# A change to a kernel

A Trainium2 kernel in Tile. Each change is traced through the code before it is run; then its result is given, and at the end why.

## The inputs

From the reference program:

~~~python
kernel_name = 'mk_conv_attn_hybrid_d4_conv_nhwc96_6cbbf9'
~~~

The reference program's inputs, by name, type and shape:

~~~text
x: float32 [4, 64, 64, 96]
L0_conv_W_in: float32 [384, 96]
L0_conv_conv_w: float32 [192, 192, 3, 3]
L0_conv_conv_b: float32 [192]
L0_conv_x_proj_w: float32 [38, 192]
L0_conv_dt_proj_w: float32 [192, 6]
L0_conv_dt_proj_b: float32 [192]
L0_conv_A_logs: float32 [192, 16]
L0_conv_Ds: float32 [192]
L0_conv_W_out: float32 [96, 192]
L1_conv_dw_kernel: float32 [3, 3, 1, 96]
L1_conv_dw_bias: float32 [96]
L1_conv_pw_kernel: float32 [1, 1, 96, 96]
L1_conv_pw_bias: float32 [96]
L1_conv_gamma: float32 [96]
L1_conv_beta: float32 [96]
L1_conv_moving_mean: float32 [96]
L1_conv_moving_var: float32 [96]
L2_attn_Wqkv: float32 [96, 288]
L2_attn_bqkv: float32 [288]
L2_attn_Wff: float32 [96, 96]
L2_attn_bff: float32 [96]
L2_ffn_W1: float32 [384, 96]
L2_ffn_b1: float32 [384]
L2_ffn_W2: float32 [96, 384]
L2_ffn_b2: float32 [96]
L3_attn_w1: float32 [192, 96]
L3_attn_bn1_gamma: float32 [192]
L3_attn_bn1_beta: float32 [192]
L3_attn_bn1_mean: float32 [192]
L3_attn_bn1_var: float32 [192]
L3_attn_r: float32 [192, 192]
L3_attn_i: float32 [192, 192]
L3_attn_rb: float32 [192]
L3_attn_ib: float32 [192]
L3_attn_w2: float32 [96, 192]
L3_attn_bn2_gamma: float32 [96]
L3_attn_bn2_beta: float32 [96]
L3_attn_bn2_mean: float32 [96]
L3_attn_bn2_var: float32 [96]
L3_ffn_W1: float32 [384, 96]
L3_ffn_b1: float32 [384]
L3_ffn_W2: float32 [96, 384]
L3_ffn_b2: float32 [96]
~~~

## The kernel

This version passes the check below. Parts that the changes do not touch are left out, as marked.

~~~python
from contextlib import ExitStack
from itertools import chain
import numpy as np
import concourse.bass as bass
import concourse.tile as tile
from concourse import mybir
from concourse._compat import with_exitstack
F32 = mybir.dt.float32
F16 = mybir.dt.float16
F8 = mybir.dt.float8e5
AF = mybir.ActivationFunctionType
ALU = mybir.AluOpType
PSUM = bass.MemoryType.PSUM
DRAM = bass.MemoryType.DRAM
NB = 4
HW = 64
L = HW * HW
C = 96
DI = 192
NS = 16
NG = DI // 8
RK = 6
BLK = 512
NBLK = L // BLK
RPB = BLK // HW
HID = 384
N1 = 64
# ... lines 28 to 34 left out
CH = 1024
NCH = L // CH
NEXT = "next"
LONG = "long"
class Region:
    def __init__(self, tc):
        self.tc, self.stack = tc, ExitStack()
    def sbuf(self, name):
        return self.stack.enter_context(self.tc.tile_pool(name=name, bufs=1, reuse_waits="tile"))
    def psum(self, name):
        return self.stack.enter_context(
            self.tc.tile_pool(name=name, bufs=1, space=PSUM, reuse_waits="tile")
# ... lines 47 to 50 left out
def layers(ctx: ExitStack, tc: tile.TileContext, a: dict, out):
    nc = tc.nc
    ca = ctx.enter_context(tc.tile_pool(name="a_const", bufs=1))
    cb = ctx.enter_context(tc.tile_pool(name="b_const", bufs=1))
    dr = ctx.enter_context(tc.tile_pool(name="dram", bufs=1, space=DRAM))
    ordered = [False]
    def const(name, shape, src, pool=None):
        t = (pool or ca).tile(shape, F32, tag=name, name=name)
        nc.sync.dma_start(t, src)
# ... lines 60 to 71 left out
    nc.vector.tensor_scalar(d4, d4, 4.0, None, ALU.mult)
    nc.scalar.activation(nega, nega, AF.Exp)
    nc.vector.tensor_scalar(nega, nega, -1.0, None, ALU.mult)
    num = ca.tile([128, 4], F32, tag="num", name="num")
    for k, v in enumerate((1.0, -1.0, 1e-5, 1.5)):
        nc.vector.memset(num[:, k : k + 1], v)
    def dram(name, shape):
        return [dr.tile(shape, F32, tag=f"{name}{b}", name=f"{name}{b}") for b in range(NB)]
    delta_s = [dram("delta_s", [DI, L]), dram("deltaT_s", [DI, L])]
    du_s = [dram("du_s", [DI, L]), dram("duT_s", [DI, L])]
    bc_s = [dram("bc_s", [2 * NS, L]), dram("bcT_s", [2 * NS, L])]
    y_s = [dram("y_s", [DI, L]), dram("yT_s", [DI, L])]
    y2_s = dram("y2_s", [DI, L])
    ud_s = dram("ud_s", [DI, L])
    sz_s = dram("sz_s", [DI, L])
    x1 = dram("x1", [C, L])
# ... lines 88 to 93 left out
    def store(dst, src):
        late.append((dst, src))
    def flush():
        for dst, src in late:
# ... lines 98 to 130 stand in the diff
    us, xps, xbs, szs = {}, {}, {}, {}
    def bank_taker(pool, n):
        free = list(range(n))
        def take(name, rows=C, cols=BLK, held=()):
            while not free:
                yield NEXT
                if held:
                    yield from settle(held)
            k = free.pop(0)
            t = pool.tile([128, BLK], F32, tag=f"bank{k}", name=name)
            return t[:rows, :cols], lambda: free.append(k)
        return take
    def settle(held):
        while held:
            cost, f, args = held.pop()
            yield cost
            f(*args)
    def until(ready):
        while not ready():
            yield NEXT
    def before_scans(b, wk, take, deep=1, more=0, prev=None):
        x = a["xT"][:, b * L : (b + 1) * L]
        xs_tag = "xs" if more else "ud"
        def count(stage):
            before = NBLK if prev is None else done[stage, prev]
            return done.get((stage, b), 0) + before - NBLK
        def project():
            stats = wk.tile([C, NBLK, 6], F32, tag="stats", name="stats")
            held = []
            for i in range(NBLK + 2):
                if i >= 2:
                    yield (0, 0, 0, 0.7)
                    nc.vector.bn_stats(stats[:, i - 2, :], held[i - 2])
# ... lines 164 to 169 stand in the diff
            nc.vector.bn_aggr(mv, stats.rearrange("p a b -> p (a b)"))
            gn = wk.tile([C, 4], F32, tag="gn", name="gn", bufs=2)
            pm, give = yield from take("pm", C, 1)
            nc.tensor.matmul(pm, lhsT=gavg, rhs=mv[:, 0:1], start=True, stop=True)
            yield NEXT
            yield (0.5, 0.3, 1, 0)
            nc.scalar.copy(gn[:, 2:3], pm)
            give()
            nc.gpsimd.tensor_tensor(gn[:, 3:4], mv[:, 0:1], gn[:, 2:3], ALU.subtract)
            nc.gpsimd.tensor_tensor(gn[:, 3:4], gn[:, 3:4], gn[:, 3:4], ALU.mult)
            nc.gpsimd.tensor_tensor(gn[:, 3:4], gn[:, 3:4], mv[:, 1:2], ALU.add)
# ... lines 181 to 184 left out
            nc.vector.tensor_scalar(gn[:, 3:4], pv, 1e-5, None, ALU.add)
# ... lines 186 to 193 left out
            nc.gpsimd.tensor_tensor(gn[:, 1:2], gn[:, 2:3], gn[:, 0:1], ALU.mult)
            nc.gpsimd.tensor_scalar(gn[:, 1:2], gn[:, 1:2], -1.0, None, ALU.mult)
            def load_x(i):
                _, lo, hi = rows_of(i)
                xb = wk.tile([C, RPB + 2, HW], F32, tag="xb", name="xb", bufs=2)
                nc.sync.dma_start(
                    xb[:, : hi - lo, :],
                    x[:, lo * HW : hi * HW].rearrange("p (r w) -> p r w", w=HW),
                )
                return xb
            nxt = load_x(0)
            for i in range(NBLK):
                yield from until(lambda: i - 2 < count("conv") and i - 2 < count("z"))
# ... lines 207 to 210 left out
                xb = xbs[b, i] = nxt
                nc.scalar.activation(
                    xb[:, :n, :], xb[:, :n, :], AF.Identity, scale=gn[:, 0:1], bias=gn[:, 1:2]
                )
                xp = xps[b, i] = wk.tile([C, 2, RPB + 2, HW], F32, tag="xp", name="xp", bufs=2)
                for c in range(2):
                    for ra, rb in ((0, 5), (5, n)):
                        p, give = yield from take("p_xp", C, (rb - ra) * HW)
# ... lines 219 to 224 left out
                        yield (0, 0.42, 0, 0)
                        nc.scalar.copy(xp[:, c, ra:rb, :], p.rearrange("p (r w) -> p r w", w=HW))
                        give()
# ... lines 228 to 233 stand in the diff
                yield from until(lambda: (b, i) in xbs and i - deep - more < count("gate"))
                yield NEXT
                r0, lo, hi = rows_of(i)
                xb = xbs.pop((b, i))
                sz = szs[b, i] = wk.tile([C, 2, BLK], F32, tag="sz", name="sz", bufs=deep + more)
                for c in range(2):
# ... lines 240 to 247 left out
                    nc.scalar.copy(sz[:, c, :], p)
                    give()
                done["z", b] = i + 1
        def convolve():
            for i in range(NBLK):
                yield from until(lambda: i < count("project"))
                r0, lo, hi = rows_of(i)
                xp = xps.pop((b, i))
                for oc in range(2):
                    p, give = yield from take("p_conv")
                    pr = p.rearrange("p (r w) -> p r w", w=HW)
                    todo = [(t, kc) for t in conv_taps() for kc in range(2)]
                    for k, ((ky, kx), kc) in enumerate(todo):
# ... lines 261 to 270 left out
                    if oc == 0:
                        yield from until(lambda: i - 2 - more < count("back"))
                        u = us[b, i] = wk.tile([C, 2, BLK], F32, tag="u", name="u", bufs=2 + more)
# ... lines 274 to 277 left out
                    nc.scalar.activation(
                        u[:, oc, :], p, AF.Identity, bias=conv_b[:, oc : oc + 1]
# ... lines 280 to 282 left out
        def k2(name, rows=C):
            return wk.tile([rows, BLK], F32, tag=name, name=name, bufs=2 * deep)
        soft = []
        def gates():
            for i in range(NBLK):
                yield from until(lambda: i < count("u") and i < count("z"))
                cols = slice(i * BLK, (i + 1) * BLK)
                u = us[b, i]
                sz = szs.pop((b, i))
                yield LONG
                flush()
                nc.scalar.activation(u, u, AF.Silu)
                nc.scalar.activation(sz, sz, AF.Silu)
                natural_exp()
# ... lines 297 to 303 stand in the diff
                    nc.scalar.mul(ud, u[:, c, :], d4[:, c : c + 1])
                    store(ud_s[b][c * C : (c + 1) * C, cols], ud)
                for c in range(2):
                    nc.tensor.matmul(
                        px, lhsT=xproj[:, c, :], rhs=u[:, c, :], start=(c == 0), stop=(c == 1)
# ... lines 309 to 315 stand in the diff
                give()
                store(bc_s[0][b][:, cols], xd[RK : RK + 2 * NS, :])
                for c in range(2):
                    rows = slice(c * C, (c + 1) * C)
                    p, give = yield from take("p_dt")
                    nc.tensor.matmul(p, lhsT=dt_w[:, rows], rhs=xd[:RK, :], start=True, stop=True)
                    yield from until(lambda: i - 1 < count("soft" + str(c)))
                    yield NEXT
                    yield (0, 1.35, 0, 0)
                    flush()
                    e, r, w, lg = k2("e"), k2("r"), k2("w"), k2("lg")
                    nc.scalar.activation(e, p, AF.Abs, bias=dt_b[:, c : c + 1])
                    nc.scalar.activation(r, p, AF.Relu, bias=dt_b[:, c : c + 1])
                    give()
                    yield (0, 1.3, 0, 0)
                    nc.scalar.activation(e, e, AF.Exp, scale=-1.0)
                    nc.scalar.activation(w, e, AF.Identity, bias=num[:C, 0:1])
                    yield (0, 1.35, 0, 0)
                    nc.scalar.activation(lg, w, AF.Ln)
                    nc.scalar.activation(w, w, AF.Identity, bias=num[:C, 1:2])
                    soft.append((e, r, w, lg, u[:, c, :]))
        def scan_inputs():
            for k in range(2 * NBLK):
                yield from until(lambda: soft)
                i, c = k // 2, k % 2
                rows, cols = slice(c * C, (c + 1) * C), slice(i * BLK, (i + 1) * BLK)
                e, r, w, lg, u = soft.pop(0)
                yield (0, 0, 1.25, 0)
                flush()
                done["back", b] = k // 2
                nc.gpsimd.tensor_tensor(w, w, e, ALU.subtract)
                yield (0, 0, 1.25, 0)
                nc.gpsimd.tensor_tensor(r, r, lg, ALU.add)
# ... lines 349 to 355 stand in the diff
                done["soft" + str(c), b] = i + 1
            yield NEXT
            flush()
# ... lines 359 to 420 stand in the diff
        flush()
        yield NEXT
    ident = const("ident", [128, 128], a["ident"], cb)
    mean_w = const("mean_w", [C, 32], a["mean_w"], cb)
    centre = const("centre", [C, C], a["centre"], cb)
# ... lines 426 to 430 left out
    tmp = setup.enter_context(tc.tile_pool(name="b_setup", bufs=4))
    tps = setup.enter_context(tc.tile_pool(name="b_setup_psum", bufs=1, space=PSUM))
    def scratch(name, shape):
        return tmp.tile(shape, F32, tag="w_tmp", name=name)
    def rsqrt(t, eps):
        nc.vector.tensor_scalar(t, t, eps, None, ALU.add)
# ... lines 437 to 442 left out
    for t in range(9):
        nc.vector.tensor_scalar(taps[:, t, :], pw, dw[:, t : t + 1], None, ALU.mult)
# ... lines 445 to 447 left out
    nc.vector.tensor_tensor(l1s[:, 0:1], l1s[:, 0:1], l1v[:, 2:3], ALU.mult)
    p = tps.tile([C, 1], F32, tag="p_dwb", name="p_dwb")
    nc.tensor.matmul(p, lhsT=pw, rhs=l1v[:, 0:1], start=True, stop=True)
    nc.vector.tensor_tensor(l1s[:, 1:2], p, l1v[:, 1:2], ALU.add)
    nc.vector.tensor_tensor(l1s[:, 1:2], l1s[:, 1:2], l1v[:, 4:5], ALU.subtract)
    nc.vector.tensor_tensor(l1s[:, 1:2], l1s[:, 1:2], l1s[:, 0:1], ALU.mult)
    nc.vector.tensor_tensor(l1s[:, 1:2], l1s[:, 1:2], l1v[:, 3:4], ALU.add)
# ... lines 455 to 460 left out
    def quantised(name, shape, src):
        t = scratch(name + "_f", shape)
        nc.sync.dma_start(t, src)
        q = cb.tile(shape, F8, tag=name, name=name)
# ... lines 465 to 470 left out
        for k, shape in (("b1", [128, 3]), ("b2", [C, 1])):
# ... lines 472 to 503 left out
    s2 = cb.tile([C, 2], F32, tag="s2", name="s2")
    nc.vector.tensor_copy(s2[:, 0:1], bn2[:, 3:4])
    rsqrt(s2[:, 0:1], 1e-5)
    nc.vector.tensor_tensor(s2[:, 0:1], s2[:, 0:1], bn2[:, 0:1], ALU.mult)
    nc.vector.tensor_tensor(s2[:, 1:2], bn2[:, 2:3], s2[:, 0:1], ALU.mult)
    nc.vector.tensor_tensor(s2[:, 1:2], bn2[:, 1:2], s2[:, 1:2], ALU.subtract)
    natural_exp()
    setup.close()
    def blk(i):
        return slice(i * BLK, (i + 1) * BLK)
    flip = [0]
    def evacuate(dst, src, relu=False):
        flip[0] ^= 1
        if ordered[0] or flip[0]:
            nc.scalar.activation(dst, src, AF.Relu if relu else AF.Copy)
        elif relu:
            nc.vector.tensor_scalar(dst, src, 0.0, None, ALU.max)
        else:
            nc.vector.tensor_copy(dst, src)
    def add_to(dst, src):
        (nc.gpsimd if ordered[0] else nc.vector).tensor_tensor(dst, dst, src, ALU.add)
    def rest(b, take, deep):
        outer = Region(tc)
        t = outer.sbuf(f"t{b}").tile([C, L], F32, tag="t", name="t")
        ready = {}
        def count(stage):
            return ready.get(stage, 0)
        def layer1(wk):
            x3 = x1[b].rearrange("p (r w) -> p r w", w=HW)
            def load(i):
                r0, lo, hi = rows_of(i)
                x = wk.tile([C, RPB + 2, HW], F32, tag="x", name="x", bufs=2)
                nc.sync.dma_start(x[:, : hi - lo, :], x3[:, lo:hi, :])
                return x
            nxt = load(0)
            yield NEXT
            held = []
            def finish(i, p, give):
                nc.scalar.activation(
                    t[:, blk(i)], p, AF.Identity, scale=l1s[:, 0:1], bias=l1s[:, 1:2]
# ... lines 544 to 546 left out
            for i in range(NBLK):
                r0, lo, hi = rows_of(i)
                x = nxt
                p, give = yield from take("p_l1", C, held=held)
# ... lines 551 to 557 stand in the diff
                    at = r0 + dy - lo
                    nc.tensor.matmul(
                        p3[:, ra:rb, ca_:cb_], lhsT=taps[:, ky * 3 + kx, :],
# ... lines 561 to 563 left out
                    if k == 2:
                        yield from settle(held)
                held.append(((0, 0.68, 0, 0), finish, (i, p, give)))
            yield NEXT
            yield from settle(held)
        def layernorm(wk, hold, dst, source, result, previous=None):
            def half_of(h):
                half = range(h * NBLK // 2, (h + 1) * NBLK // 2)
# ... lines 572 to 598 stand in the diff
                yield NEXT
                yield (0, 1.9, 0, 0)
                nc.scalar.activation(y, pv, AF.Ln, bias=num[:, 2:3])
                nc.scalar.activation(y, y, AF.Exp, scale=-0.5)
                nc.scalar.activation(w, y, AF.Square)
                yield NEXT
                yield (0, 0, 0, 0.7)
# ... lines 606 to 614 stand in the diff
                    nc.vector.tensor_tensor(dst[:, blk(i)], hold[:, blk(i)], pr, ALU.mult, **kept)
                    give()
                    ready[result] = i + 1
                held = []
                for i in half:
                    pr, give = yield from take("p_rstd", C, held=held)
                    yield (1, 0, 0, 0)
                    nc.tensor.matmul(pr, lhsT=pick[:, i - half[0], :], rhs=y, start=True, stop=True)
                    yield from settle(held)
                    held.append(((0, 0, 0, 0.7), scale, (i, pr, give)))
                yield NEXT
                yield from settle(held)
            return [half_of(0), half_of(1)]
        def attention(wk, ln):
            yield from until(lambda: count("ln_a") > 0)
            pg, give_g = yield from take("p_gram", C + 1, C + 1)
            before = None
            def gram(i, lt):
                for j in range(4):
                    nc.tensor.matmul(
                        pg, lhsT=lt[:, j, :], rhs=lt[:, j, :],
                        start=(i == 0 and j == 0), stop=(i == NBLK - 1 and j == 3),
                    )
            for i in range(NBLK):
                yield from until(lambda: count("ln_a") > i)
# ... lines 640 to 642 left out
                for j in range(4):
                    at = i * BLK + j * 128
                    nc.tensor.transpose(pt[:, j, :], ln[:C, at : at + 128], ident[:C, :C])
                if before is not None:
                    gram(*before)
                yield (0, 0.6, 0, 0)
                lt = wk.tile([128, 4, C + 1], F32, tag="lt", name="lt", bufs=2)
# ... lines 650 to 652 left out
                before = (i, lt)
            yield NEXT
            gram(*before)
            def small(name, rows, cols=C):
                return wk.tile([rows, cols], F32, tag="at", name=name, bufs=5)
# ... lines 658 to 686 left out
            bias = wk.tile([C, 1], F32, tag="at_bias", name="at_bias")
            nc.scalar.activation(bias, p, AF.Identity, bias=bff)
            give()
            def add(i, p, give):
                nc.vector.scalar_tensor_tensor(
                    t[:, blk(i)], p, bias, t[:, blk(i)], ALU.add, ALU.add
                )
                give()
                ready["t2"] = i + 1
            held = []
            for i in range(NBLK):
                p, give = yield from take("p_att", C, held=held)
                yield (1, 0, 0, 0)
                nc.tensor.matmul(p, lhsT=m, rhs=ln[:C, blk(i)], start=True, stop=True)
                yield from settle(held)
                held.append(((0, 0, 0, 0.7), add, (i, p, give)))
            yield NEXT
            yield from settle(held)
        def feed_forward(wk, weights, q, source, result, write=None):
# ... lines 706 to 708 left out
            def first():
                for i in range(NBLK):
                    yield from until(lambda: count(source) > i and count(result) > i - 2)
                    y = wk.tile([128, 3, BLK], F16, tag="y16", name="y16", bufs=2)
                    held = []
                    def out_of(j, p, give):
                        nc.scalar.copy(y[:, j, :], p)
                        give()
                        nc.scalar.activation(
                            y[:, j, :], y[:, j, :], AF.Relu, bias=b1[:, j : j + 1]
                        )
                    for j in range(3):
                        p, give = yield from take("p_f1", 128, held=held)
                        yield (0.3, 0, 0, 0)
                        nc.tensor.matmul(
                            p, lhsT=w1[:, j * 128 : (j + 1) * 128], rhs=q[:, blk(i)],
                            start=True, stop=True,
                        )
                        yield from settle(held)
                        held.append(((0, 1.2, 0, 0), out_of, (j, p, give)))
                    yield from settle(held)
                    yield (0, 0, 1.8, 0)
                    h = wk.tile([128, 3, BLK], F8, tag="h8", name="h8", bufs=2)
                    engine.tensor_copy(h, y, saturate=False)
                    hs[i] = h
            def second():
                for i in range(NBLK):
                    yield from until(lambda: i in hs)
# ... lines 737 to 739 left out
                    h = hs.pop(i)
                    for j in range(3):
                        nc.tensor.matmul(
# ... lines 743 to 749 stand in the diff
                    give()
                    nc.scalar.activation(z, z, AF.Identity, bias=b2)
                    engine.tensor_tensor(t[:, blk(i)], t[:, blk(i)], z, ALU.add)
                    if write is not None:
                        write(i)
                    ready[result] = i + 1
                yield NEXT
                flush()
            return [second(), first()]
        def filter_in(wk, ln):
            ln3 = ln.rearrange("p (n1 n2) -> p n1 n2", n2=N1)
            def third(hc):
                hs = slice(hc * N1, (hc + 1) * N1)
                yield from until(lambda: count("hb") >= hc)
                hb = wk.tile([128, N1, N1], F32, tag="hb", name="hb")
                z = wk.tile([128, N1, N1], F32, tag="z", name="z")
                def gate(k, p, give):
                    nc.vector.scalar_tensor_tensor(
                        hb[:, 8 * k : 8 * k + 8, :], p, 0.0,
                        filt[:, hs].unsqueeze(1).broadcast_to([128, 8, N1]), ALU.max, ALU.mult,
                    )
                    give()
                    if k == 0:
                        nc.vector.tensor_tensor(hb[:, 0, :], hb[:, 0, :], imp[:, hs], ALU.add)
                held = []
                for k in range(8):
# ... lines 776 to 785 left out
                    yield from settle(held)
                    held.append(((0, 0, 0, 0.7), gate, (k, p, give)))
                yield NEXT
                yield from settle(held)
# ... lines 790 to 793 left out
                for k in range(8):
# ... lines 795 to 804 left out
                    yield from settle(held)
                    held.append(((0, 0.65, 0, 0), out_of, (k, p, give)))
                ready["hb"] = hc + 1
# ... lines 808 to 826 stand in the diff
            def project(k0, ya, yb, po):
                for j in range(4):
                    nc.tensor.matmul(po[:, j, :], lhsT=ya[:, j, :], rhs=w2a, start=True, stop=False)
                    nc.tensor.matmul(
                        po[:, j, :], lhsT=yb[:, j // 2, :], rhs=w2b[:, j % 2, :],
                        start=False, stop=True,
                    )
            for k0 in range(0, N1 + 4, 4):
# ... lines 835 to 844 stand in the diff
                                pa[hc * N1 : (hc + 1) * N1, j, :], lhsT=z[:, hc, j, :],
                                rhs=tw[:, j, :], start=True, stop=True,
                            )
# ... lines 848 to 850 left out
                    for j in range(4):
                        at = N1 * (j % 2)
                        nc.tensor.matmul(
                            pb[at : at + N1, j // 2, :], lhsT=z[:, 2, j, :], rhs=tw[:, j, :],
                            start=True, stop=True,
                        )
                    ya = wk.tile([128, 4, 128], F32, tag="ya", name="ya", bufs=2 * deep)
                    evacuate(ya, pa, relu=True)
                    give_a()
                if before is not None:
# ... lines 861 to 863 left out
                    project(*before, po)
                if k0 < N1:
                    yield (0, 0.4, 0, 0)
                    yb = wk.tile([128, 2, 128], F32, tag="yb", name="yb", bufs=2 * deep)
                    evacuate(yb, pb, relu=True)
                    give_b()
                if before is not None:
                    yield (0, 0.5, 0, 0)
                    evacuate(os_[:, before[0] : before[0] + 4, :], po)
                    give()
                before = (k0, ya, yb)
        def filter_turn(os_, vs):
# ... lines 876 to 879 left out
            for k in range(C // 8):
                p, give = yield from take("p_idft1", 128, held=held)
                p = p.rearrange("p (c n) -> p c n", n=N1)
                for j in range(8):
                    if j % 4 == 0:
                        yield (1.3, 0, 0, 0)
                    for ri in range(2):
                        nc.tensor.matmul(
                            p[ri * N1 : (ri + 1) * N1, j, :], lhsT=os_[:, :, 8 * k + j],
                            rhs=idft1[:, ri, :], start=True, stop=True,
                        )
                yield from settle(held)
# ... lines 892 to 912 stand in the diff
                p, give = yield from take("p_idft2", C, held=held)
# ... lines 914 to 929 stand in the diff
        ln = normal.sbuf(f"ln{b}").tile([C + 1, L], F32, tag="ln", name="ln")
        nc.gpsimd.memset(ln[C : C + 1, :], 1.0)
        mid = Region(tc)
        wk = mid.sbuf(f"mid{b}")
        q8 = wk.tile([C, L], F8, tag="q8", name="q8")
        yield [
            *layernorm(wk, ln[:C, :], ln[:C, :], "t3", "ln_s", "q8"),
            *feed_forward(wk, ffn2, q8, "q8", "t3"),
# ... lines 938 to 940 left out
            layer1(wk),
        ], [mid]
        inner = Region(tc)
# ... lines 944 to 950 stand in the diff
        yield [filter_out(inner.sbuf(f"filter_out{b}"), vs)], [inner, wide]
        def write(i):
            store(out[:, b * L + i * BLK : b * L + (i + 1) * BLK], t[:, blk(i)])
        last = Region(tc)
        wk = last.sbuf(f"last{b}")
        hold = wk.tile([C, L], F32, tag="hold", name="hold")
        q8 = wk.tile([C, L], F8, tag="q8", name="q8")
        ready["t4"] = NBLK
        yield [
            *feed_forward(wk, ffn3, q8, "q8_3", "t5", write),
            *layernorm(wk, hold, q8, "t4", "q8_3"),
        ], [last, outer]
    def within(name, make):
        region = Region(tc)
        yield from make(region.sbuf(name))
        yield NEXT
        region.close()
# ... lines 968 to 977 stand in the diff
                chain(*pair)
                for pair in zip(*(before_scans(k, wk, take, 1, 1, j and ahead[0] or None) for j, k in enumerate(ahead)))
            ], [region]
        else:
            region = Region(tc)
            wk = region.sbuf(f"pre{ahead[0]}") if ahead else None
# ... lines 984 to 998 stand in the diff
        return slice(q * CH, (q + 1) * CH)
    halves = [(b, o) for b in range(NB) for o in ((0, 1) if b < NB - 1 else (1, 0))]
    phases = [(b, g, o) for b, o in halves for g in range(NG)]
    N = len(phases)
    dls, Bs, Ss, reps, pys, yss = {}, {}, {}, {}, {}, {}
    def load_delta(n, q):
        if n < N:
            b, g, o = phases[n]
            t = dls[n, q] = big.tile([128, CH], F32, tag="dl", name="dl", bufs=5)
            nc.sync.dma_start(
                t, delta_s[o][b][g * 8 : g * 8 + 8, chunk(q)].unsqueeze(0).broadcast_to([NS, 8, CH])
            )
    def load_du(n, q):
        if n < N:
            b, g, o = phases[n]
            t = Bs[n, q] = big.tile([128, CH], F32, tag="B", name="B", bufs=8)
            nc.sync.dma_start(
                t, du_s[o][b][g * 8 : g * 8 + 8, chunk(q)].unsqueeze(0).broadcast_to([NS, 8, CH])
            )
    def load_rep(h, k, q):
        if h < len(halves):
            b, o = halves[h]
            t = reps[h, k, q] = big.tile([128, CH], F32, tag=f"rep{k}", name=f"rep{k}", bufs=NCH)
            nc.sync.dma_start(
                t,
                bc_s[o][b][k * NS : (k + 1) * NS, chunk(q)].unsqueeze(1).broadcast_to([NS, 8, CH]),
            )
    def times_b(n, q):
        if n < N:
            nc.gpsimd.tensor_tensor(Bs[n, q], Bs[n, q], reps[n // NG, 0, q], ALU.mult)
    def times_c(n, q):
        if n >= 0:
            nc.gpsimd.tensor_tensor(Ss[n, q], Ss[n, q], reps[n // NG, 1, q], ALU.mult)
    def decay(n, q):
        if n < N:
            pa = ps.tile([128, CH], F32, tag="pa", name="pa", bufs=2)
            g = phases[n][1]
            nc.scalar.activation(pa, dls[n, q], AF.Exp, scale=nega[:, g : g + 1])
            return pa
    def reduce(n, half):
        if n < 0:
            return
        py = pys[n, half] = ps.tile([128, BLK], F32, tag="py", name="py")
        for j in range(4):
            q, k = 2 * half + j // 2, j % 2
            nc.tensor.matmul(
                py[32 * j : 32 * j + 32, :], lhsT=red, rhs=Ss[n, q][:, k * BLK : (k + 1) * BLK],
                start=True, stop=True,
            )
    def result(n, half):
        if n >= 0:
            ys = yss[n, half] = big.tile([128, BLK], F32, tag="ys", name="ys", bufs=2)
            nc.scalar.copy(ys, pys.pop((n, half)))
    def store_result(n, half):
# ... lines 1053 to 1055 left out
        ys = yss.pop((n, half))
        for j in range(4):
            i = 4 * half + j
            nc.sync.dma_start(
                y_s[o][b][g * 8 : g * 8 + 8, i * BLK : (i + 1) * BLK], ys[32 * j : 32 * j + 8, :]
            )
# ... lines 1062 to 1073 stand in the diff
            launch(s[1][1])
            s[1] = next(s[0], None)
    def launch(gen):
        s = [gen, None]
        advance(s)
        if s[1] is not None:
            streams.append(s)
# ... lines 1081 to 1084 left out
    def stage():
        while not streams:
# ... lines 1087 to 1092 left out
            if got is None:
                stages.pop(0)
            else:
# ... lines 1096 to 1102 stand in the diff
        for s in list(streams):
            while s[1] is not None:
                if s[1] == NEXT:
                    advance(s)
                    break
                if s[1] == LONG:
                    if step != 4:
                        break
                    cost = (0, 5.0, 0, 0)
                else:
# ... lines 1113 to 1119 stand in the diff
                streams.remove(s)
    def drain():
        idle = 0
        while stage():
            idle += 1
            assert idle < 3000, [(g[0].__name__, g[1], g[0].gi_frame.f_locals) for g in streams]
            for s in list(streams):
                while s[1] is not None:
# ... lines 1128 to 1131 left out
                if s[1] is None:
                    streams.remove(s)
    head = Region(tc)
    begin(before_scans(0, head.sbuf("pre0"), bank_taker(head.psum("head_psum"), 8), 2), [head])
    drain()
    core = ExitStack()
    big = core.enter_context(tc.tile_pool(name="scan", bufs=1))
    ps = core.enter_context(tc.tile_pool(name="scan_psum", bufs=1, space=PSUM))
    beside = Region(tc)
    take = bank_taker(beside.psum("beside_psum"), 3)
# ... lines 1142 to 1232 left out
def host_layout(i):
    f = lambda v: np.ascontiguousarray(v)
    cols = lambda v, n: f(v.reshape(n, -1).T)
# ... lines 1236 to 1290 left out
    turn = lambda k: np.exp(2j * np.pi * (k % L) / L)
    def pairs(m, axis):
# ... lines 1293 to 1305 left out
def kernel(**inputs):
# ... lines 1307 to 1310 left out
    for name, v in host_layout({k: np.asarray(v) for k, v in inputs.items()}).items():
        arrays[f"in_{name}"] = v
        args[name] = nc.dram_tensor(
# ... lines 1314 to 1320 left out
~~~

## The check

Each version is built for the chip and then run in the instruction-level simulator with its race detector on. The run must end, and the outputs must be finite and agree with the reference within bounds. A version can fail by a data race, a semaphore race, a deadlock, NaN or inf, wrong values, a read of memory that it has not written, or a refusal by the build. The simulator fills memory that was never written with NaN and refuses most reads of bytes that still belong to an earlier tile. Tile gives a tile its slot at its first write; tiles of one tag take their slots in the order in which the code first writes them, while other ready work may be reordered; a deadlock over slots is found when the kernel is built. The race detector takes semaphore waits and drains, with what follows from them, as order. Queue order serves between TensorE's matmuls and transposes, except in the row-tile case below; on another engine it does not order a compute instruction's write after an earlier compute instruction's read, whatever the distance. It also counts as data races, when nothing orders them, two engines on one PSUM bank and 32-partition quadrant, reads included; two matmuls from different row tiles of one tiling mode into one bank and quadrant; and two Pool instructions in which different Q7 cores both read or both write the same 16 partitions, the cores being counted from each operand's start partition. A wait on an engine's compute instruction covers its earlier compute instructions. Most reads of SBUF or PSUM bytes last written under another tensor's name are refused, padding included.

## Change 1, to the kernel above

~~~diff
--- before.py
+++ after.py
@@ -98,33 +98,52 @@
             nc.sync.dma_start(dst, src)
         late.clear()
     done = {}
-    def turn(pool, src, dst, width=CH):
-        n = src.shape[0]
-        t = pool.tile([C, L], F32, tag="turn", name="turn")
-        nc.sync.dma_start(t[:n, :], src)
+    def turn(pool, pairs, roomy):
+        width = CH if roomy else CH // 4
+        w = width // HW
+        def load(k):
+            src = pairs[k][0]
+            t = pool.tile([C, L], F32, tag="turn", name="turn", bufs=2 if roomy else 1)
+            nc.sync.dma_start(t[: src.shape[0], :], src)
+            return t
+        def copy(o, t, q):
+            nc.scalar.copy(
+                o.rearrange("p (w h) -> p w h", h=HW),
+                t.rearrange("p (h w) -> p w h", w=HW)[:, q * w : (q + 1) * w, :],
+            )
+        nxt = None
+        for k, (src, dst) in enumerate(pairs):
+            if nxt is None:
+                yield (0, 0, 0, 0, 6.3)
+                nxt = load(k)
+                for _ in range(5):
+                    yield NEXT
+            t, nxt = nxt, None
+            if roomy and k + 1 < len(pairs):
+                yield (0, 0, 0, 0, 6.3)
+                nxt = load(k + 1)
+            n = src.shape[0]
+            for q in range(L // width):
+                yield (0, 1.94 * width / CH, 0, 0, 6.3 * width / L)
+                flush()
+                o = pool.tile([C, width], F32, tag="turned", name="turned", bufs=3 if roomy else 2)
+                copy(o[:n, :], t[:n, :], q)
+                store(dst[:, q * width : (q + 1) * width], o[:n, :])
+                if not roomy:
+                    yield NEXT
+                    flush()
+                    yield NEXT
         yield NEXT
-        for q in range(L // width):
-            yield (0, 1.94 * width / CH, 0, 0)
-            flush()
-            o = pool.tile([C, width], F32, tag="turned", name="turned", bufs=2)
-            w = width // HW
-            nc.scalar.copy(
-                o[:n, :].rearrange("p (w h) -> p w h", h=HW),
-                t[:n, :].rearrange("p (h w) -> p w h", w=HW)[:, q * w : (q + 1) * w, :],
-            )
-            store(dst[:, q * width : (q + 1) * width], o[:n, :])
-    def turns(pool, b):
-        yield from turn(pool, bc_s[0][b], bc_s[1][b])
-        for c in range(2):
-            rows = slice(c * C, (c + 1) * C)
-            yield from turn(pool, delta_s[0][b][rows, :], delta_s[1][b][rows, :])
-            yield from turn(pool, du_s[0][b][rows, :], du_s[1][b][rows, :])
         flush()
-    def turn_back(pool, b, width=CH):
-        for c in range(2):
-            rows = slice(c * C, (c + 1) * C)
-            yield from turn(pool, y_s[1][b][rows, :], y2_s[b][rows, :], width)
-        flush()
+    def halves_of(src, dst):
+        return [(src[k * C : (k + 1) * C, :], dst[k * C : (k + 1) * C, :]) for k in range(2)]
+    def turns(pool, b, roomy):
+        pairs = [(bc_s[0][b], bc_s[1][b])]
+        for s in (delta_s, du_s):
+            pairs += halves_of(s[0][b], s[1][b])
+        yield from turn(pool, pairs, roomy)
+    def turn_back(pool, b, roomy):
+        yield from turn(pool, halves_of(y_s[1][b], y2_s[b]), roomy)
     def rows_of(i):
         r0 = RPB * i
         return r0, max(r0 - 1, 0), min(r0 + RPB + 1, HW)
@@ -164,6 +183,7 @@
                 else:
                     yield NEXT
                 if i < NBLK:
+                    yield (0, 0, 0, 0, 0.8)
                     held.append(wk.tile([C, BLK], F32, tag=xs_tag, name="xs", bufs=2 * deep))
                     nc.sync.dma_start(held[i], x[:, i * BLK : (i + 1) * BLK])
             mv = wk.tile([C, 2], F32, tag="mv", name="mv")
@@ -228,6 +248,7 @@
                 done["project", b] = i + 1
                 if i + 1 < NBLK:
                     yield from until(lambda: i - 1 < count("z"))
+                    yield (0, 0, 0, 0, 1)
                     nxt = load_x(i + 1)
         def project_z():
             for i in range(NBLK):
@@ -297,7 +318,7 @@
                 store(sz_s[b].rearrange("(c p) l -> p c l", p=C)[:, :, cols], sz)
                 yield NEXT
                 px, give = yield from take("p_xd", RK + 2 * NS)
-                yield (1.2, 1.44, 0, 0)
+                yield (1.2, 1.44, 0, 0, 2)
                 flush()
                 for c in range(2):
                     ud = k2("ud")
@@ -309,7 +330,7 @@
                     )
                 yield NEXT
                 done["gate", b] = i + 1
-                yield (1, 0.57, 0, 0)
+                yield (1, 0.57, 0, 0, 1.6)
                 flush()
                 xd = wk.tile([RK + 2 * NS, BLK], F32, tag="xd", name="xd")
                 nc.scalar.copy(xd, px)
@@ -349,7 +370,7 @@
                 yield (0, 0, 1.25, 0)
                 nc.gpsimd.tensor_tensor(r, r, w, ALU.subtract)
                 store(delta_s[0][b][rows, cols], r)
-                yield (0, 0, 1.25, 0)
+                yield (0, 0, 1.25, 0, 1.6)
                 flush()
                 nc.gpsimd.tensor_tensor(u, r, u, ALU.mult)
                 store(du_s[0][b][rows, cols], u)
@@ -359,62 +380,66 @@
             done["back", b] = NBLK
             yield NEXT
         return [scan_inputs(), gates(), convolve(), project_z(), project()]
-    def post(wk, take, b):
-        def load(i, c):
-            rows, cols = slice(c * C, (c + 1) * C), slice(i * BLK, (i + 1) * BLK)
-            ts = []
-            for name, src in (("y_in", y_s[0]), ("u_in", ud_s), ("y2_in", y2_s), ("sz_in", sz_s)):
-                t = wk.tile(
-                    [C, BLK], F32, tag=name, name=name, bufs=1 if name in ("u_in", "y2_in") else 2
-                )
-                nc.sync.dma_start(t, src[b][rows, cols])
-                ts.append(t)
-            return ts
+    def post(wk, take, b, ahead):
+        def load(name, src, k, bufs):
+            i, c = divmod(k, 2)
+            t = wk.tile([C, BLK], F32, tag=name, name=name, bufs=bufs)
+            nc.sync.dma_start(t, src[b][c * C : (c + 1) * C, i * BLK : (i + 1) * BLK])
+            return t
+        def load_terms(k):
+            terms = (("y_in", y_s[0]), ("u_in", ud_s), ("y2_in", y2_s))
+            return [load(name, src, k, 1 + ahead) for name, src in terms]
+        nxt = []
+        for k in range(1 + ahead):
+            yield (0, 0, 0, 0, 2.4)
+            nxt.append(load_terms(k))
         yield NEXT
-        nxt = load(0, 0)
         yield NEXT
         sums = {}
-        def gate(i, c, p, give, sz):
-            y = wk.tile([C, BLK], F32, tag="y", name="y", bufs=2)
-            nc.vector.tensor_tensor(y, p, sz, ALU.mult)
+        used = set()
+        def gate(k, p, give, sz):
+            nc.vector.tensor_tensor(sz, p, sz, ALU.mult)
             give()
-            sums[i, c] = y
+            sums[k] = sz
         def add_up():
-            nonlocal nxt
             held = []
             for k in range(2 * NBLK):
-                i, c = k // 2, k % 2
-                yield from until(lambda: len(sums) < 2)
+                yield from until(lambda: k < 2 or k - 2 in used)
+                yield (0, 0, 0, 0, 0.8)
+                sz = load("sz_in", sz_s, k, 2)
                 p, give = yield from take("p_y", C, held=held)
-                y, u, y2, sz = nxt
                 yield (2.4, 0, 0, 0)
                 flush()
-                for j, x in enumerate((y, u, y2)):
+                for j, x in enumerate(nxt.pop(0)):
                     nc.tensor.matmul(p, lhsT=ident[:C, :C], rhs=x, start=(j == 0), stop=(j == 2))
                 yield from settle(held)
-                held.append(((0, 0, 0, 0.7), gate, (i, c, p, give, sz)))
-                yield NEXT
-                if k + 1 < 2 * NBLK:
-                    nxt = load(*divmod(k + 1, 2))
+                held.append(((0, 0, 0, 0.7), gate, (k, p, give, sz)))
+                yield NEXT
+                if k + 1 + ahead < 2 * NBLK:
+                    yield (0, 0, 0, 0, 2.4)
+                    nxt.append(load_terms(k + 1 + ahead))
             yield from settle(held)
         yield ("beside", add_up())
         for i in range(NBLK):
             cols = slice(i * BLK, (i + 1) * BLK)
             p = None
+            flush()
+            xr = wk.tile([C, BLK], F32, tag="xr", name="xr", bufs=ahead)
+            nc.sync.dma_start(xr, a["xT"][:, b * L + i * BLK : b * L + (i + 1) * BLK])
             for c in range(2):
-                yield from until(lambda: (i, c) in sums)
+                yield from until(lambda: 2 * i + c in sums)
                 if c == 0:
                     p, give = yield from take("p_out")
                 yield (0.9, 0, 0, 0)
-                y = sums.pop((i, c))
+                y = sums.pop(2 * i + c)
                 nc.tensor.matmul(p, lhsT=w_out[:, c, :], rhs=y, start=(c == 0), stop=(c == 1))
-            flush()
-            xr = wk.tile([C, BLK], F32, tag="xr", name="xr")
-            nc.sync.dma_start(xr, a["xT"][:, b * L + i * BLK : b * L + (i + 1) * BLK])
-            yield NEXT
-            yield (0, 0.63, 0, 0.7)
+                used.add(2 * i + c)
+            yield NEXT
+            yield (0, 0, 0, 0.7)
             nc.vector.tensor_tensor(xr, p, xr, ALU.add)
             give()
+            yield NEXT
+            yield (0, 0.63, 0, 0, 1.6)
             nc.scalar.activation(xr, xr, AF.Relu)
             store(x1[b][:, cols], xr)
         yield NEXT
@@ -551,7 +576,7 @@
                 p3 = p.rearrange("p (r w) -> p r w", w=HW)
                 for k, (ky, kx) in enumerate(conv_taps()):
                     if k % 3 == 0:
-                        yield (2.4, 0, 0, 0)
+                        yield (2.4, 0, 0, 0, 0 if k else 1)
                         if k == 0 and i + 1 < NBLK:
                             nxt = load(i + 1)
                     dy, dx, ra, rb, ca_, cb_ = tap_window(ky, kx, r0)
@@ -572,27 +597,35 @@
                 yield from until(lambda: count(source) > half[0])
                 yield from until(lambda: h == 0 or (result, "var", 0) in ready)
                 pv, give_v = yield from take("p_var", 128)
-                before = None
-                def variance(i, sq):
+                held, squares = [], []
+                def variance():
+                    i, sq = squares.pop(0)
                     at = 32 * (i - half[0])
                     nc.tensor.matmul(pv[at : at + 32, :], lhsT=mean_w, rhs=sq, start=True, stop=True)
-                for i in half:
-                    yield from until(lambda: count(source) > i)
-                    pm, give = yield from take("p_mean", C)
-                    yield (0.9, 0, 0, 0)
-                    nc.tensor.matmul(pm, lhsT=centre, rhs=t[:, blk(i)], start=True, stop=True)
-                    if before is not None:
-                        yield (0.9, 0, 0, 0)
-                        variance(*before)
-                    yield (0, 1.25, 0, 0)
+                def centred(i, pm, give):
+                    if squares:
+                        variance()
                     sq = wk.tile([C, BLK], F32, tag=f"sq{h}", name="sq", bufs=deep)
                     nc.scalar.copy(hold[:, blk(i)], pm)
                     nc.scalar.activation(sq, pm, AF.Square)
                     give()
-                    before = (i, sq)
-                yield NEXT
-                yield (1, 0, 0, 0)
-                variance(*before)
+                    squares.append((i, sq))
+                for i in half:
+                    yield from until(lambda: count(source) > i)
+                    pm, give = yield from take("p_mean", C, held=held)
+                    yield (0.9, 0, 0, 0)
+                    nc.tensor.matmul(pm, lhsT=centre, rhs=t[:, blk(i)], start=True, stop=True)
+                    if squares:
+                        yield (0.9, 0, 0, 0)
+                        variance()
+                    yield from settle(held)
+                    held.append(((0, 1.25, 0, 0), centred, (i, pm, give)))
+                while held or squares:
+                    yield NEXT
+                    if squares:
+                        yield (0.9, 0, 0, 0)
+                        variance()
+                    yield from settle(held)
                 yield from until(lambda: h == 0 or count(result) >= NBLK // 2)
                 yield from until(lambda: previous is None or count(previous) == NBLK)
                 y, w = (wk.tile([128, BLK], F32, tag=k, name=k, bufs=deep) for k in ("rs_y", "rs_w"))
@@ -606,9 +639,11 @@
                 nc.vector.scalar_tensor_tensor(w, pv, 1e-5, w, ALU.add, ALU.mult)
                 give_v()
                 ready[result, "var", h] = True
+                yield NEXT
                 yield (0, 0.65, 1.3, 0)
                 nc.scalar.activation(w, w, AF.Identity, scale=-0.5, bias=num[:, 3:4])
                 (nc.gpsimd if ordered[0] else nc.vector).tensor_tensor(y, y, w, ALU.mult)
+                yield NEXT
                 yield NEXT
                 def scale(i, pr, give):
                     kept = {} if dst.dtype == F32 else {"saturate": False}
@@ -743,7 +778,7 @@
                             p, lhsT=w2[:, j, :], rhs=h[:, j, :], start=(j == 0), stop=(j == 2)
                         )
                     yield NEXT
-                    yield (0, 1.1, 1.3, 0)
+                    yield (0, 1.1, 1.3, 0, 0.8 if write else 0)
                     flush()
                     z = wk.tile([C, BLK], F16, tag="z16", name="z16", bufs=2)
                     nc.scalar.copy(z, p)
@@ -808,19 +843,21 @@
                 yield NEXT
                 yield from settle(held)
                 yield NEXT
+                yield (0, 0, 0, 0, 8)
                 nc.sync.dma_start(z_s[b][:, hc, :], z.rearrange("p k c -> p (k c)"))
             for hc in range(3):
                 yield from third(hc)
         def filter_mid(wk, os_):
             def load(k0):
-                z = wk.tile([128, 3, 4, N1], F32, tag="zl", name="zl", bufs=2 * deep)
+                z = wk.tile([128, 3, 4, N1], F32, tag="zl", name="zl", bufs=3)
                 nc.sync.dma_start(
                     z.rearrange("p h k c -> p h (k c)"), z_s[b][:, :, k0 * N1 : (k0 + 4) * N1]
                 )
-                tw = wk.tile([128, 4, 128], F32, tag="tw", name="tw", bufs=2 * deep)
+                tw = wk.tile([128, 4, 128], F32, tag="tw", name="tw", bufs=3)
                 nc.sync.dma_start(tw, a["dft2"][:, k0 : k0 + 4, :])
                 return z, tw
-            nxt = load(0)
+            nxt = [load(0), load(4)]
+            yield (0, 0, 0, 0, 5)
             yield NEXT
             yield NEXT
             before = None
@@ -835,10 +872,10 @@
                 if k0 < N1:
                     pa, give_a = yield from take("p_dft2a", 128)
                     pa = pa.rearrange("p (k m) -> p k m", m=128)
-                    yield (2.4, 0, 0, 0)
-                    z, tw = nxt
-                    if k0 + 4 < N1:
-                        nxt = load(k0 + 4)
+                    yield (2.4, 0, 0, 0, 2.6)
+                    z, tw = nxt.pop(0)
+                    if k0 + 8 < N1:
+                        nxt.append(load(k0 + 8))
                     for j in range(4):
                         for hc in range(2):
                             nc.tensor.matmul(
@@ -892,21 +929,23 @@
                 held.append(((0, 0.65, 0, 0), out_of, (k, p, give)))
             yield NEXT
             yield from settle(held)
+        def shift():
+            for i in range(NBLK):
+                yield (0, 0.63, 0, 0)
+                nc.scalar.activation(t[:, blk(i)], t[:, blk(i)], AF.Identity, bias=s2[:, 1:2])
         def filter_out(wk, vs):
             t3 = t.rearrange("p (n1 n2) -> p n2 n1", n2=N1)
             def load(n0):
-                tw = wk.tile([128, 4, N1], F32, tag="itw", name="itw", bufs=2 * deep)
+                tw = wk.tile([128, 4, N1], F32, tag="itw", name="itw", bufs=3 * deep)
                 nc.sync.dma_start(tw, a["idft2"][:, n0 : n0 + 4, :])
                 return tw
-            nxt = [load(0), load(4)]
+            nxt = [load(0), load(4), load(8)]
+            yield NEXT
             yield NEXT
             def add(n0, p, give):
-                for h in (0, 4):
-                    o = wk.tile([C, 4, N1], F32, tag="o_bn", name="o_bn", bufs=2 * deep - 1)
-                    nc.scalar.activation(
-                        o, p[:, h : h + 4, :], AF.Identity, scale=s2[:, 0:1], bias=s2[:, 1:2]
-                    )
-                    add_to(t3[:, n0 + h : n0 + h + 4, :], o)
+                nc.vector.scalar_tensor_tensor(
+                    t3[:, n0 : n0 + 8, :], p, s2[:, 0:1], t3[:, n0 : n0 + 8, :], ALU.mult, ALU.add
+                )
                 give()
             held = []
             for n0 in range(0, N1, 8):
@@ -914,16 +953,16 @@
                 p = p.rearrange("p (n m) -> p n m", m=N1)
                 for j in range(8):
                     if j % 4 == 0:
-                        yield (1, 0, 0, 0)
+                        yield (1, 0, 0, 0, 0.5)
                         tw = nxt.pop(0)
                     nc.tensor.matmul(
                         p[:, j, :], lhsT=vs[:, n0 + j, :], rhs=tw[:, j % 4, :],
                         start=True, stop=True,
                     )
-                    if j % 4 == 3 and n0 + j + 5 < N1:
-                        nxt.append(load(n0 + j + 5))
+                    if j % 4 == 3 and n0 + j + 9 < N1:
+                        nxt.append(load(n0 + j + 9))
                 yield from settle(held)
-                held.append(((0, 0.7, 1.5, 0), add, (n0, p, give)))
+                held.append(((0, 0, 0, 0.7), add, (n0, p, give)))
             yield NEXT
             yield from settle(held)
         normal = Region(tc)
@@ -944,7 +983,7 @@
         yield [filter_in(inner.sbuf(f"filter_in{b}"), ln)], [inner, normal]
         wide, inner = Region(tc), Region(tc)
         os_ = wide.sbuf(f"os{b}").tile([128, N1, C], F32, tag="os", name="os")
-        yield [filter_mid(inner.sbuf(f"filter_mid{b}"), os_)], [inner]
+        yield [filter_mid(inner.sbuf(f"filter_mid{b}"), os_), shift()], [inner]
         vs = wide.sbuf(f"vs{b}").tile([128, N1, C], F32, tag="vs", name="vs")
         yield [filter_turn(os_, vs)], []
         inner = Region(tc)
@@ -968,10 +1007,10 @@
     def surroundings(b, take):
         ahead = {0: (1, 2), 1: (3,)}.get(b, ())
         def after():
-            yield from within(f"back{b}", lambda wk: turn_back(wk, b - 1, CH // 4 if ahead else CH))
-            yield from within(f"post{b}", lambda wk: post(wk, take, b - 1))
+            yield from within(f"back{b}", lambda wk: turn_back(wk, b - 1, not ahead))
+            yield from within(f"post{b}", lambda wk: post(wk, take, b - 1, 1 if ahead else 2))
         if b == 0:
-            yield [within("turn0", lambda wk: turns(wk, 0))], []
+            yield [within("turn0", lambda wk: turns(wk, 0, True))], []
             region = Region(tc)
             wk = region.sbuf("pre12")
             yield [
@@ -984,15 +1023,15 @@
             streams = [g for k in ahead for g in before_scans(k, wk, take)]
             yield [after(), *streams], [region]
         for k in ahead:
-            yield [within(f"turn{k}", lambda wk: turns(wk, k))], []
+            yield [within(f"turn{k}", lambda wk: turns(wk, k, True))], []
         if b > 0:
             yield from rest(b - 1, take, 1)
     def last_back():
-        yield [within("back_last", lambda wk: turn_back(wk, NB - 1))], []
+        yield [within("back_last", lambda wk: turn_back(wk, NB - 1, True))], []
     def tail():
         region = Region(tc)
         take = bank_taker(region.psum("tail_psum"), 8)
-        yield [within("tail_post", lambda wk: post(wk, take, NB - 1))], []
+        yield [within("tail_post", lambda wk: post(wk, take, NB - 1, 2))], []
         yield from rest(NB - 1, take, 2)
         region.close()
     def chunk(q):
@@ -1062,12 +1101,12 @@
     stages = []
     streams = []
     closing = []
-    credit = [0.0] * 4
+    credit = [0.0] * 5
     gains = [
-        (2.6, 1.2, 0.2, 0.4), (2.6, 1.8, 0.8, 0.4), (0.4, 1.8, 0.8, 0.4), (2.6, 1.2, 0.8, 0.4),
-        (2.6, 3.2, 2.2, 0.4), (2.6, 2.0, 0.8, 0.4), (2.6, 2.0, 0.8, 0.4), (0.6, 2.0, 0.8, 0.4),
+        (3, 1.6, 0.2, 0.4, 1), (3, 1.2, 0.8, 0.4, 1), (1, 1.8, 0.8, 0.4, 1), (3, 1.8, 0.8, 0.4, 1),
+        (3, 2.6, 2.2, 0.4, 1), (3, 2.0, 0.8, 0.4, 1), (3, 2.0, 0.8, 0.4, 1), (1, 2.0, 0.8, 0.4, 1),
     ]
-    cap = (4.0, 3.4, 2.6, 1.4)
+    cap = (4.0, 3.4, 2.6, 1.4, 4.0)
     def advance(s):
         s[1] = next(s[0], None)
         while isinstance(s[1], tuple) and s[1][0] == "beside":
@@ -1096,7 +1135,7 @@
                 begin(*got)
         return True
     def pieces(step):
-        for e in range(4):
+        for e in range(5):
             credit[e] = min(cap[e], credit[e] + gains[step][e])
         if not stage():
             return
@@ -1113,7 +1152,7 @@
                     cost = s[1]
                     if any(c > 0 and credit[e] < min(c, cap[e]) - 0.5 for e, c in enumerate(cost)):
                         break
-                for e in range(4):
+                for e in range(len(cost)):
                     credit[e] -= cost[e]
                 advance(s)
             if s[1] is None:
~~~

### Trace

1. Hunks in order.
- `turn`/`turns`/`turn_back`: one generator over `pairs`. Tag `turn` has 2 or 1 slots of 16 KiB, tag `turned` 3 or 2. Loads can be prefetched.
- `project`, `gates`, `scan_inputs`: a fifth (DMA) cost, and yields before the `xs` and `xb` loads.
- `post`: prefetched `y_in`/`u_in`/`y2_in` with `1 + ahead` slots, `sz_in` gated in place, `xr` loaded earlier with `ahead` slots.
- `layer1`: a fifth cost only.
- `layernorm`: `pm` evacuation deferred through `held`, plus a `squares` list.
- `feed_forward`, `filter_in`: costs only.
- `filter_mid`: `zl` and `tw` get 3 slots and two loads ahead.
- `shift` and `filter_out`: the bias gets a ScalarE pass of its own, the scale-and-add goes to VectorE. `itw` gets three loads ahead.
- Scheduler: five credits, new gains.

2. `turn`, roomy, five pairs. Pair 0 is loaded, then `load(1)` fills the second slot before the copies of pair 0. At k=1, `load(2)` takes pair 0's slot, whose four copies are already written in the code. At k=4 nothing more is loaded. In each trip `flush()` precedes the new `turned` tile, so the previous store is issued before a slot is asked for. When not roomy, `nxt` is None each time and the only `turn` slot is refilled after all 16 copies. When roomy, the closing `yield NEXT` and `flush()` issue the last store. No slot cycle here.

3. Could the prefetch of the second half of `y_s[1]` be emitted before the scan's last `store_result`? The caller's trigger is in omitted lines, so old and new times are compared. Old: the first load came on launch, and the second after one NEXT and four copies of 1.94 ACT credits, about four steps on. New: the first load waits for 3.5 DMA credits, spends 6.3 and leaves at most -2.3. Then come five NEXTs, and the second needs 3.5 again at 1 per step, so about six steps. Both loads come no earlier than before.

4. `before_scans`. In `project`, trip i first emits `bn_stats` of i-2, then yields, then loads i. With `2 * deep` slots the reader of the reused slot is already emitted. For `load_x`, `until(lambda: i - 1 < count("z"))` precedes the new yield and `count` only grows, so the two `xb` slots still suffice.

5. `post`, ahead=1. Sets 0 and 1 are loaded. At k=0 set 0 is popped, three matmuls read it, then set 2 takes its slots. At k=7 set 9 takes 7's. At k=14, `14 + 2 < 16` fails and loading stops. With ahead=2, three sets have three slots.
`sz_in` has 2 slots, and trip k waits for `k - 2 in used`. `used.add` follows the `w_out` matmul that reads the gated tile, so all accesses to the old tile precede the load. At k=2, gate 0 was settled in trip 1, so `sums[0]` exists and the main stream can use it.
`xr` with one slot: `flush()` right before the tile issues the store of the former `xr`. Legal.

6. Can `post` starve on 3 banks? At k=2 the gate of 1 holds one bank while 0 is awaited, and the main stream needs one for `p_out`. `p_conv` can hold a second while awaiting `back`. The third circulates among takers that release it, such as `p_dt`, whose wait is on `scan_inputs`, which takes no bank. If `take` finds none, it settles its own `held`. No closed cycle.

7. `layernorm`, half 0. Trip 0: `pm0`, held. Trip 1: `pm1`, then settle writes `sq0`. Trip 2: `variance()` reads `sq0`, settle writes `sq1`. Trip 3: variance 1, settle writes `sq2`. The ending loop does variance 2, `sq3`, variance 3. If `take` settles early, `if squares: variance()` in `centred` empties the list first. At most one square is pending, so `bufs=deep` of 1 is enough, and all four row groups of `pv` are written.

8. New hazard: `until(lambda: count(source) > i)` now runs while `held` keeps a `pm` bank. With 3 banks, can `pv`, `pm` and `pg` shut out the producer? `layer1` has `held` nonempty between blocks, or a current bank. When `take` fails it settles its own, and `while not free` then takes that bank with no yield between. So `layer1` always keeps one bank to its end, and three others cannot all be taken. `attention` in its `p_att` loop keeps one likewise.

9. The producer `feed_forward` does let its bank go between blocks. Suppose `ln_s` half 0 holds `pv` and `pm` awaiting `t3`, and the `q8` norm's half 1 holds its `pv`. Half 1 asks for its first `pm` straight after `pv`, while ffn cannot start until half 0 has scaled a block. From then it keeps a `pm` through its four blocks. Its remaining wait, `count(result) >= NBLK // 2`, depends on half 0's `p_rstd` loop, which also retains one bank until done. After that `give_v()` needs no new bank. So `pv` returns and ffn proceeds. This is the narrowest place, but no printed line closes a cycle.

10. `filter_mid`: at k0, z is popped and `load(k0 + 8)` is issued before k0's matmuls. Live sets are k0, k0+4, k0+8: three, with three slots. k0-4 had all its matmuls in its own trip. The last load is at k0=52, for 60. `filter_out`: loads 0, 4, 8, then `n0 + j + 9` after a group's matmuls; at n0=48, j=3 it loads 60. Sixteen groups, three slots.

11. Arithmetic and operands. Before: t + (s0·p + s1). Now `shift` adds s1 on eight blocks, beside `filter_mid`, which does not touch `t`; stages end before the next begins. `scalar_tensor_tensor` has one PSUM input, which the Trainium skill's PSUM page allows for VectorE (at most one). Its output is fp32 SBUF with the same start partition. The strided `t3` view is the one used before.

12. Space: `turn` grows from 24 to 44 KiB in its own region, while the filter stages hold `t`, `os` and `vs`, 16+24+24 KiB. `post` with ahead=1 has nine 2 KiB tiles as before. Non-roomy `turn` is unchanged. The full total cannot be formed.

13. Scheduler: `len(cost)` covers four- and five-part costs and the LONG cost. Costs above the cap need only cap minus 0.5. `turns` costs about 63 DMA steps of the 192 in a half of 24 phases at 8 steps. What happens if preparation of later images runs late lies in omitted lines.

14. Forecast: no certain fault found. The riskiest access is the deferred `pm` bank across `until`, closed for `layer1` and `attention` by the producers retaining their own bank in `take`, and for `feed_forward` by the argument of step 9. A pass is the likelier result; the remainder is a bank deadlock or a late stage.

Verdict before the run: it passes the check (chance of passing: 73 in 100).

### Result

The version passed the check.

## Why change 1 passed

A near version deadlocked:

~~~text
DeadlockException: Deadlock detected!
Tile lt_30148 (needed by I-30149, InstMemset from kernel.py::683) is waiting for a slot of tag 'lt' (without tag= or offset=, a tile's tag is its name) of pool 'mid3' (bufs=2); all of that tag's slots are held by lt_30124, lt_30136.
Tile y_in_29682 (needed by I-29683, InstDMACopy from kernel.py::387) is waiting for a slot of tag 'y_in' (without tag= or offset=, a tile's tag is its name) of pool 'tail_post' (bufs=3); all of that tag's slots are held by y_in_29656, y_in_29662, y_in_29668.
[cut]
~~~

From that version to this one:

~~~diff
--- before.py
+++ after.py
@@ -604,4 +604,6 @@
                     nc.tensor.matmul(pv[at : at + 32, :], lhsT=mean_w, rhs=sq, start=True, stop=True)
                 def centred(i, pm, give):
+                    if squares:
+                        variance()
                     sq = wk.tile([C, BLK], F32, tag=f"sq{h}", name="sq", bufs=deep)
                     nc.scalar.copy(hold[:, blk(i)], pm)
~~~

The weak point is the `sq{h}` tag in `layernorm`: `bufs=deep`, one slot wherever `rest` runs with deep 1. `centred` can now run early, because `take("p_mean", C, held=held)` settles `held` when no bank is free. In trip 2 that calls `centred` for block 1 while `squares` still holds block 0. The line `if squares: variance()` inside `centred` emits block 0's reader first, so the new `sq` asks for a slot whose readers are already written.

The near version lacks exactly that line. There `sq` of block 1 needs block 0's slot, whose reader `variance()` comes only after the next `centre` matmul. That matmul can need the bank that block 1's Square must free first. With the TensorE work kept in code order this is a cycle, and the build stops with `DeadlockException`. With deep 2 at most two squares pend, so two slots suffice.

The printed part of the message names `lt` and `y_in`, not `sq`. Both belong to the last image and are likely victims behind the blocked engines; the cut part may name `sq`. The rule, that a tile gets its slot at its first write once the holder's readers allow it, comes from Tile's behaviour and the message.

On a chip. No chip run of this version is shown, and a pass in the simulator leaves that open.

The trace in hindsight. The forecast was right. Step 7 decided it: it considered `take` settling early, quoted the guard in `centred`, and counted at most one pending square against one slot. The recounts agree: load 60 at k0=52 and at n0=48 with j=3, the `turn` tags from 24 to 44 KiB, nine `post` tiles before and after, five pairs at 12.6 making 63.

Step 14 ranked the retained `pm` bank as riskiest; the near run points to the `sq` slot that step 7 had closed. The pass settles the bank doubts of steps 6, 8 and 9 for this build, and the late-stage doubt of step 13. Steps 3, 9, 11, 12 and 13 lean partly on left-out lines.

To carry over. When a callback that writes a rotating tile is deferred and may also be run early by a bank wait, check on the early path that the reader of the tile still holding the slot is emitted before the new tile's first write, using the smallest `bufs`.
